# First raw Bass version of the two-layer graph network (hyperbolic layer, then concat-linear layer, each with residual and layernorm), streaming the transposed adjacency in 1024-row blocks with hand-placed semaphores

A Trainium2 kernel in raw Bass, reviewed for correctness before it was run.

## The reference

~~~python
import numpy as np
import jax
import jax.numpy as jnp
def _softmax(x, axis=-1):
    return jax.nn.softmax(x, axis=axis)
def _gelu(x):
    return jax.nn.gelu(x, approximate=True)
def _silu(x):
    return jax.nn.silu(x)
def _sigmoid(x):
    return jax.nn.sigmoid(x)
def _layernorm(x, axis=-1, eps=1e-05):
    m = jnp.mean(x, axis=axis, keepdims=True)
    v = jnp.var(x, axis=axis, keepdims=True)
    return (x - m) / jnp.sqrt(v + eps)
def _scatter_add(tgt, idx, src, axis=0):
    return tgt.at[idx].add(src)
def _segment_sum(src, seg, n):
    return jax.ops.segment_sum(src, seg, n)
kernel_name = 'mk_adj_resnorm_d2_adj_r2_3b35c4'
def setup_inputs(seed: int=0):
    np.random.seed(seed)
    _w = jnp.asarray
    def _rec_inputs():
        import jax
        import jax.numpy as jnp
        _gk = jax.random.key(seed)
        x = -6.503e-05 + 0.07158 * jax.random.normal(jax.random.fold_in(_gk, 1), (8192, 128), jnp.float32)
        _a = jax.random.bernoulli(jax.random.fold_in(_gk, 2), 0.000244141, (8192, 8192))
        _a = jnp.logical_or(_a, jnp.eye(8192, dtype=bool))
        _af = _a.astype(jnp.float32)
        _af = _af / jnp.maximum(_af.sum(-1, keepdims=True), 1.0)
        adj = _af
        return (x, adj)
    x, adj = _rec_inputs()
    def _L0_gnn_setup():
        import jax, jax.numpy as jnp
        import numpy as np
        EPS = 1e-05
        MIN_NORM = 1e-15
        def _norm(x):
            return jnp.maximum(jnp.linalg.norm(x, axis=-1, keepdims=True), MIN_NORM)
        def _artanh(x):
            return jnp.arctanh(jnp.clip(x, -1.0 + EPS, 1.0 - EPS))
        def expmap0(u):
            un = _norm(u)
            return jnp.tanh(un) * u / un
        def logmap0(y):
            yn = _norm(y)
            return _artanh(yn) * y / yn
        def mobius_matvec(W, x):
            mx = x @ W
            xn = _norm(x)
            mxn = _norm(mx)
            res = jnp.tanh(mxn / xn * _artanh(xn)) * mx / mxn
            zero = jnp.all(mx == 0.0, axis=-1, keepdims=True)
            return jnp.where(zero, 0.0, res)
        def mobius_scalar_mul(r, x):
            xn = _norm(x)
            return jnp.tanh(r * _artanh(xn)) * x / xn
        def _clamp_abs(x, eps=1e-10):
            return jnp.where(x >= 0.0, jnp.maximum(x, eps), jnp.minimum(x, -eps))
        key = jax.random.key(seed)
        k1, k2, k3 = jax.random.split(key, 3)
        N, D_IN, D_OUT = (4096, 128, 128)
        AVG_DEG = 64.0
        v = 0.1 * jax.random.normal(k1, (N, D_IN), dtype=jnp.float32)
        X = expmap0(v)
        mask = (jax.random.uniform(k2, (N, N)) < AVG_DEG / N).astype(jnp.float32)
        mask = mask + jnp.eye(N, dtype=jnp.float32)
        A_hat = mask / mask.sum(-1, keepdims=True)
        W = jax.random.uniform(k3, (D_IN, D_OUT), dtype=jnp.float32)
        return {'X': X, 'A_hat': A_hat, 'W': W}
    _L0_gnn_all = _L0_gnn_setup()
    _L0_gnn_in = {k: v for k, v in _L0_gnn_all.items() if k in ('W',)}
    del _L0_gnn_all
    def _L1_gnn_setup():
        import jax, jax.numpy as jnp
        import numpy as np
        IN_DIM = 128
        OUT_DIM = 128
        N = 8192
        key = jax.random.key(seed)
        k_x, k_adj, k_w, k_b = jax.random.split(key, 4)
        x = jax.random.normal(k_x, (N, IN_DIM), dtype=jnp.float32)
        adj = jax.random.uniform(k_adj, (N, N), dtype=jnp.float32)
        bound = 1.0 / np.sqrt(2 * IN_DIM)
        W = jax.random.uniform(k_w, (OUT_DIM, 2 * IN_DIM), dtype=jnp.float32, minval=-bound, maxval=bound)
        b = jax.random.uniform(k_b, (OUT_DIM,), dtype=jnp.float32, minval=-bound, maxval=bound)
        return {'x': x, 'adj': adj, 'W': W, 'b': b}
    _L1_gnn_all = _L1_gnn_setup()
    _L1_gnn_in = {k: v for k, v in _L1_gnn_all.items() if k in ('W', 'b')}
    del _L1_gnn_all
    return {'x': x, 'adj': adj, 'L0_gnn_W': _L0_gnn_in['W'], 'L1_gnn_W': _L1_gnn_in['W'], 'L1_gnn_b': _L1_gnn_in['b']}
def reference(x, adj, L0_gnn_W, L1_gnn_W, L1_gnn_b):
    import jax
    import jax.numpy as jnp
    def _L0_gnn_ref(X, A_hat, W):
        import jax, jax.numpy as jnp
        import numpy as np
        EPS = 1e-05
        MIN_NORM = 1e-15
        def _norm(x):
            return jnp.maximum(jnp.linalg.norm(x, axis=-1, keepdims=True), MIN_NORM)
        def _artanh(x):
            return jnp.arctanh(jnp.clip(x, -1.0 + EPS, 1.0 - EPS))
        def expmap0(u):
            un = _norm(u)
            return jnp.tanh(un) * u / un
        def logmap0(y):
            yn = _norm(y)
            return _artanh(yn) * y / yn
        def mobius_matvec(W, x):
            mx = x @ W
            xn = _norm(x)
            mxn = _norm(mx)
            res = jnp.tanh(mxn / xn * _artanh(xn)) * mx / mxn
            zero = jnp.all(mx == 0.0, axis=-1, keepdims=True)
            return jnp.where(zero, 0.0, res)
        def mobius_scalar_mul(r, x):
            xn = _norm(x)
            return jnp.tanh(r * _artanh(xn)) * x / xn
        def _clamp_abs(x, eps=1e-10):
            return jnp.where(x >= 0.0, jnp.maximum(x, eps), jnp.minimum(x, -eps))
        XW = mobius_matvec(W, X)
        sq = jnp.sum(XW * XW, axis=-1, keepdims=True)
        gamma = 2.0 / jnp.maximum(1.0 - sq, EPS)
        nominator = A_hat @ (gamma * XW)
        denominator = _clamp_abs(A_hat @ (gamma - 1.0))
        two_mean = nominator / denominator
        m = mobius_scalar_mul(0.5, two_mean)
        r = A_hat.sum(-1, keepdims=True)
        AXW = mobius_scalar_mul(r, m)
        return expmap0(jax.nn.relu(logmap0(AXW)))
    def _L1_gnn_ref(x, adj, W, b):
        import jax, jax.numpy as jnp
        import numpy as np
        IN_DIM = 128
        OUT_DIM = 128
        N = 8192
        h_N = jnp.matmul(adj, x)
        h_cat = jnp.concatenate([x, h_N], axis=-1)
        out = jnp.maximum(jnp.einsum('nd,od->no', h_cat, W) + b, 0.0)
        return out
    x = _layernorm(x + _L0_gnn_ref(x, adj, L0_gnn_W), axis=-1)
    x = _layernorm(x + _L1_gnn_ref(x, adj, L1_gnn_W, L1_gnn_b), axis=-1)
    return x
_drawn_inputs = setup_inputs
def setup_inputs(seed=0):
    import zlib
    import numpy as np
    out = dict(_drawn_inputs(seed))
    spreads = {}
    factors = {}
    for name, (base, spread) in spreads.items():
        noise = np.random.default_rng([zlib.crc32(name.encode()), seed]).standard_normal(out[name].shape)
        drawn = base * np.exp(spread * noise) if base else spread * noise
        out[name] = jnp.asarray(drawn.astype(out[name].dtype))
    for name, factor in factors.items():
        out[name] = (out[name] * factor).astype(out[name].dtype)
    return out
~~~

## The kernel

A first version; none has passed the check yet.

The kernel computes both graph layers in one launch. It streams the transposed adjacency block by block and multiplies it in float32r with a hi/lo split of both operands, to keep near-fp32 accuracy. While row block i of the first layer is accumulated, the columns whose layer-1 input already exists are also fed to the second layer, so that only the upper triangle and row 0 are read a second time. SP loads, ACT rounds the high parts, DVE makes the low parts and the row epilogues, PE multiplies and transposes, and Pool handles residual tiles and stores, all tied together by counting semaphores.

~~~python
from contextlib import ExitStack
import numpy as np
import concourse.bass as bass
from concourse import mybir
F32 = mybir.dt.float32
F32R = mybir.dt.float32r
BF16 = mybir.dt.bfloat16
ALU = mybir.AluOpType
ACT = mybir.ActivationFunctionType
X_AXIS = mybir.AxisListType.X
P = 128
N = 8192
D = 128
BLOCK = 1024
NB = N // BLOCK
TPB = BLOCK // P
NT = N // P
GT = 2
GROUPS = TPB // GT
BANK = 512
HALVES = BLOCK // BANK
SPLIT_SLOTS = 2
EXT = 4
EPS = 1e-5
MIN_NORM_SQ = 1e-30
DEN_EPS = 1e-10
CLIP = float(np.float32(1.0) - np.float32(EPS))
ATANH_CLIP = float(np.arctanh(np.float64(np.float32(CLIP))))
SERIES_BELOW = 0.25
SERIES = [1.0 / 15, 1.0 / 13, 1.0 / 11, 1.0 / 9, 1.0 / 7, 1.0 / 5, 1.0 / 3]
CHUNK_TILES = BANK // P
CHUNKS = NT // CHUNK_TILES
SETUP_SLICE = 8
def build(nc, adj_t, x, x_t, w0, w1_t, bias, out):
    with ExitStack() as ctx:
        def sb(name, shape, dt=F32):
            return ctx.enter_context(nc.sbuf_tensor(name, shape, dt))
        def ps(name, shape):
            return ctx.enter_context(nc.psum_tensor(name, shape, F32))
        def sem(name):
            return ctx.enter_context(nc.semaphore(name))
        feats = sb("feats", [P, 2, NT, D])
        partial = sb("partial", [P, NB, BLOCK])
        raw = sb("raw", [P, GROUPS, GT, BLOCK])
        a_hi = sb("a_hi", [P, SPLIT_SLOTS, GT, BLOCK], F32R)
        a_lo = sb("a_lo", [P, SPLIT_SLOTS, GT, BLOCK], F32R)
        f_hi = sb("f_hi", [P, SPLIT_SLOTS, 2, GT, D], F32R)
        f_lo = sb("f_lo", [P, SPLIT_SLOTS, 2, GT, D], F32R)
        f_ext = sb("f_ext", [P, SPLIT_SLOTS, GT, P], F32R)
        extras = sb("extras", [P, NT, EXT], F32R)
        sums_t = sb("sums_t", [P, BLOCK])
        ext_t = sb("ext_t", [EXT, BLOCK])
        x_res = sb("x_res", [P, TPB, D])
        big_a = sb("big_a", [P, TPB, D])
        big_b = sb("big_b", [P, TPB, D])
        x1_t = sb("x1_t", [P, BLOCK])
        y_out = sb("y_out", [P, TPB, D])
        w0_sb = sb("w0_sb", [P, D])
        w1_sb = sb("w1_sb", [P, 2, D])
        bias_sb = sb("bias_sb", [1, D])
        ones_row = sb("ones_row", [1, P])
        ident = sb("ident", [P, P])
        zeros = sb("zeros", [P, BANK], BF16)
        ext_rows = sb("ext_rows", [P, TPB, EXT])
        st = sb("st", [P, 16, TPB])
        st0 = sb("st0", [P, 8, NT])
        x_rows = feats[:, 1]
        x_cols = partial[:].rearrange("p a b -> p (a b)")
        p_l0 = ps("p_l0", [P, BLOCK])
        p_ext = ps("p_ext", [P, BLOCK])
        p_l1 = ps("p_l1", [P, BLOCK])
        p_misc = ps("p_misc", [P, BLOCK])
        banks = [t[:, h * BANK:(h + 1) * BANK] for t in (p_l0, p_ext, p_l1, p_misc) for h in range(HALVES)]
        misc_rows = p_misc[:].rearrange("p (t d) -> p t d", d=D)
        ident_zeroed = sem("ident_zeroed")
        ident_ready = sem("ident_ready")
        consts_ready = sem("consts_ready")
        weights_landed = sem("weights_landed")
        x_rows_landed = sem("x_rows_landed")
        x_cols_landed = sem("x_cols_landed")
        mx_ready = sem("mx_ready")
        mx_copied = sem("mx_copied")
        setup_ratio = sem("setup_ratio")
        setup_norms_sq = sem("setup_norms_sq")
        setup_norms = sem("setup_norms")
        setup_log = sem("setup_log")
        setup_angle = sem("setup_angle")
        setup_tanh = sem("setup_tanh")
        feats_ready = sem("feats_ready")
        raw_landed = [sem(f"raw_landed{s}") for s in range(GROUPS)]
        split_slot_free = sem("split_slot_free")
        f_hi_ready = sem("f_hi_ready")
        f_ready = sem("f_ready")
        a_hi_ready = sem("a_hi_ready")
        a_lo_ready = sem("a_lo_ready")
        sums_ready = sem("sums_ready")
        l0_copied = sem("l0_copied")
        ext_copied = sem("ext_copied")
        partial_copied = sem("partial_copied")
        rows_ready = sem("rows_ready")
        ext_read = sem("ext_read")
        mean_norm_sq = sem("mean_norm_sq")
        mean_norm = sem("mean_norm")
        ratio_ready = sem("ratio_ready")
        log_ready = sem("log_ready")
        relu_norm_sq = sem("relu_norm_sq")
        relu_norm = sem("relu_norm")
        relu_tanh = sem("relu_tanh")
        var0_ready = sem("var0_ready")
        std0_ready = sem("std0_ready")
        x1_ready = sem("x1_ready")
        x_res_landed = sem("x_res_landed")
        x1_staged = sem("x1_staged")
        x1t_ready = sem("x1t_ready")
        x1t_copied = sem("x1t_copied")
        hn_copied = sem("hn_copied")
        linear_ready = sem("linear_ready")
        linear_read = sem("linear_read")
        var1_ready = sem("var1_ready")
        std1_ready = sem("std1_ready")
        y_ready = sem("y_ready")
        y_stored = sem("y_stored")
        dve_step = sem("dve_step")
        class Steps:
            def __init__(self, base=0):
                self.base, self.n = base, 0
            def done(self, dve, instruction):
                self.n += 1
                instruction.then_inc(dve_step, 1)
                dve.wait_ge(dve_step, self.base + self.n)
        def wide(stat, width=D):
            return stat.unsqueeze(2).to_broadcast([P, stat.shape[1], width])
        def artanh(dve, steps, c, ratio_out, ratio_sem):
            num, den = ratio_out
            steps.done(dve, nc.vector.tensor_scalar(den, c, -1.0, 1.0, ALU.mult, ALU.add))
            steps.done(dve, nc.vector.reciprocal(den, den))
            steps.done(dve, nc.vector.tensor_scalar(num, c, 1.0, None, ALU.add))
            nc.vector.tensor_tensor(num, num, den, ALU.mult).then_inc(ratio_sem, 1)
        def artanh_end(dve, steps, c, log, t1, t2, result):
            steps.done(dve, nc.vector.tensor_tensor(t1, c, c, ALU.mult))
            steps.done(dve, nc.vector.tensor_scalar(t2, t1, SERIES[0], SERIES[1], ALU.mult, ALU.add))
            for coefficient in SERIES[2:] + [1.0]:
                steps.done(dve, nc.vector.tensor_tensor(t2, t2, t1, ALU.mult))
                steps.done(dve, nc.vector.tensor_scalar(t2, t2, coefficient, None, ALU.add))
            steps.done(dve, nc.vector.tensor_tensor(t2, t2, c, ALU.mult))
            steps.done(dve, nc.vector.tensor_scalar(log, log, 0.5, None, ALU.mult))
            steps.done(dve, nc.vector.tensor_tensor(t2, t2, log, ALU.subtract))
            steps.done(dve, nc.vector.tensor_scalar(t1, c, SERIES_BELOW, None, ALU.is_lt))
            steps.done(dve, nc.vector.tensor_tensor(t2, t2, t1, ALU.mult))
            steps.done(dve, nc.vector.tensor_tensor(result, log, t2, ALU.add))
        def centre(dve, steps, rows, square, mean, var, var_sem):
            steps.done(dve, nc.vector.tensor_reduce(mean, rows, X_AXIS, ALU.add))
            steps.done(dve, nc.vector.tensor_scalar(mean, mean, 1.0 / D, None, ALU.mult))
            steps.done(dve, nc.vector.tensor_tensor(rows, rows, wide(mean), ALU.subtract))
            steps.done(dve, nc.vector.tensor_tensor(square, rows, rows, ALU.mult))
            steps.done(dve, nc.vector.tensor_reduce(var, square, X_AXIS, ALU.add))
            nc.vector.tensor_scalar(var, var, 1.0 / D, EPS, ALU.mult, ALU.add).then_inc(var_sem, 1)
        def down(top, k):
            return k * -1 + top
        def visit_1a(i, j):
            return i * (2 * NB - 2) + j * 2
        def visit_1b(i, j):
            return i * (2 * NB - 2) + j * 2 + 2 * NB
        def visit_2a(j):
            return j * 2 + 2 * NB * NB
        def visit_2b(u, v):
            return u * (u + 1) + v * 2 + 2 * NB * (NB + 1)
        block = ctx.enter_context(nc.Block())
        @block.sync
        def _(sp):
            x_view = x.rearrange("(t p) d -> p t d", p=P)
            sp.dma_start(w0_sb[:], w0).then_inc(weights_landed, 16)
            for c in range(4):
                cols = slice(c * (N // 4), (c + 1) * (N // 4))
                sp.dma_start(x_cols[:, cols], x_t[:, cols]).then_inc(x_cols_landed, 16)
                sp.wait_ge(x_cols_landed, 16 * (c + 1))
            sp.dma_start(x_rows, x_view).then_inc(x_rows_landed, 16)
            sp.dma_start(w1_sb[:], w1_t.rearrange("(c p) o -> p c o", p=P)).then_inc(weights_landed, 16)
            sp.dma_start(bias_sb[:], bias).then_inc(weights_landed, 16)
            def load(i, j, n2):
                for g in range(GROUPS):
                    sp.wait_ge(a_lo_ready, n2 * (TPB // 2) + GT * (g + 1) - TPB)
                    sp.dma_start(raw[:, g], adj_t[i, j, g]).then_inc(raw_landed[g], 16)
            for g in range(GROUPS):
                sp.dma_start(raw[:, g], adj_t[0, 0, g]).then_inc(raw_landed[g], 16)
            with sp.Fori(1, NB) as j:
                load(0, j, visit_1a(0, j))
            with sp.Fori(1, NB) as i:
                with sp.Fori(i, NB) as j:
                    load(i, j, visit_1a(i, j))
                with sp.Fori(0, i) as j:
                    load(i, j, visit_1b(i, j))
            with sp.Fori(0, NB) as j:
                load(0, j, visit_2a(j))
            with sp.Fori(0, NB - 1) as u:
                with sp.Fori(0, u + 1) as v:
                    load(down(NB - 1, u), down(NB - 1, v), visit_2b(u, v))
        @block.gpsimd
        def _(pool):
            nc.gpsimd.memset(ident[:], 0.0).then_inc(ident_zeroed, 1)
            nc.gpsimd.memset(zeros[:], 0.0).then_inc(consts_ready, 1)
            nc.gpsimd.memset(ones_row[:], 1.0).then_inc(consts_ready, 1)
            pool.wait_ge(ident_zeroed, 1)
            nc.gpsimd.affine_select(out=ident[:], in_=ident[:], compare_op=ALU.not_equal, fill=1.0, base=0,
                                    pattern=[[-1, P]], channel_multiplier=1).then_inc(ident_ready, 1)
            x_view = x.rearrange("(b t p) d -> b p t d", p=P, t=TPB)
            pool.dma_start(x_res[:], x_view[0]).then_inc(x_res_landed, 16)
            with pool.Fori(1, NB) as i:
                pool.wait_ge(x1_ready, i)
                pool.dma_start(x_res[:], x_view[i]).then_inc(x_res_landed, 16)
            y_view = out.rearrange("(b t p) d -> b p t d", p=P, t=TPB)
            def stage_x1(i):
                nc.gpsimd.tensor_copy(x_res[:], feats[:, 1, bass.ds(i * TPB, TPB)]).then_inc(x1_staged, 1)
            pool.wait_ge(x1_ready, NB)
            stage_x1(0)
            pool.wait_ge(x1t_ready, 1)
            stage_x1(NB - 1)
            pool.wait_ge(y_ready, 1)
            pool.dma_start(y_view[0], y_out[:]).then_inc(y_stored, 16)
            with pool.Fori(2, NB) as s:
                pool.wait_ge(x1t_ready, s)
                stage_x1(down(NB, s))
                pool.wait_ge(y_ready, s)
                pool.dma_start(y_view[down(NB + 1, s)], y_out[:]).then_inc(y_stored, 16)
            pool.wait_ge(y_ready, NB)
            pool.dma_start(y_view[1], y_out[:]).then_inc(y_stored, 16)
            pool.wait_ge(y_stored, 16 * NB)
        @block.tensor
        def _(pe):
            pe.sem_inc(split_slot_free, SPLIT_SLOTS)
            pe.wait_ge(ident_ready, 1)
            pe.wait_ge(consts_ready, 2)
            pe.wait_ge(weights_landed, 16)
            for c in range(CHUNKS):
                if c % (CHUNKS // 4) == 0:
                    pe.wait_ge(x_cols_landed, 16 * (c // (CHUNKS // 4) + 1))
                if c >= len(banks):
                    pe.wait_ge(mx_copied, c - len(banks) + 1)
                for t in range(CHUNK_TILES):
                    mm = pe.matmul(banks[c % len(banks)][:, t * D:(t + 1) * D],
                                   x_cols[:, (c * CHUNK_TILES + t) * P:(c * CHUNK_TILES + t + 1) * P],
                                   w0_sb[:], start=True, stop=True)
                mm.then_inc(mx_ready, 1)
            def products(acc, stationary, moving, start):
                for h in range(HALVES):
                    mm = pe.matmul(acc[:, h * BANK:(h + 1) * BANK], stationary,
                                   moving[:, h * BANK:(h + 1) * BANK],
                                   start=start, stop=False, skip_group_check=True)
                return mm
            def visit(n2, layer0, layer1, first=False):
                for g in range(GROUPS):
                    s = g % SPLIT_SLOTS
                    group = n2 * (GROUPS // 2) + g
                    pe.wait_ge(f_ready, group * 2 + 2)
                    for t in range(GT):
                        pe.wait_ge(a_lo_ready, group * GT + (t + 1))
                        start = first and g == 0 and t == 0
                        hi, lo = a_hi[:, s, t], a_lo[:, s, t]
                        if layer0:
                            products(p_l0, f_hi[:, s, 0, t], hi, start)
                            products(p_l0, f_hi[:, s, 0, t], lo, False)
                            products(p_l0, f_lo[:, s, 0, t], hi, False)
                            products(p_ext, f_ext[:, s, t], hi, start)
                            mm = products(p_ext, f_ext[:, s, t], lo, False)
                        if layer1:
                            products(p_l1, f_hi[:, s, 1, t], hi, start and not layer0)
                            products(p_l1, f_hi[:, s, 1, t], lo, False)
                            mm = products(p_l1, f_lo[:, s, 1, t], hi, False)
                    mm.then_inc(split_slot_free, 1)
            def open_l1():
                for h in range(HALVES):
                    pe.matmul(p_l1[:, h * BANK:(h + 1) * BANK], zeros[:, 0:P], zeros[:],
                              start=True, stop=False, skip_group_check=True)
            def close():
                pe.matmul(p_l0[:, 0:1], zeros[:, 0:P], zeros[:, 0:1], start=False, stop=False,
                          skip_group_check=True).then_inc(sums_ready, 1)
            def turn_rows(i):
                pe.wait_ge(l0_copied, i + 1)
                pe.wait_ge(ext_copied, i + 1)
                pe.wait_ge(partial_copied, i + 1)
                for t in range(TPB):
                    pe.transpose(misc_rows[:, t], sums_t[:, t * P:(t + 1) * P], ident[:])
                for t in range(TPB):
                    mm = pe.transpose(p_l1[:, t * EXT:(t + 1) * EXT], ext_t[:, t * P:(t + 1) * P],
                                      ident[0:EXT, 0:EXT])
                mm.then_inc(rows_ready, 1)
            pe.wait_ge(mx_copied, CHUNKS)
            visit(0, True, False, first=True)
            with pe.Fori(1, NB) as j:
                visit(visit_1a(0, j), True, False)
            close()
            with pe.Fori(1, NB - 1) as i:
                turn_rows(i - 1)
                visit(visit_1a(i, i), True, False, first=True)
                with pe.Fori(i + 1, NB) as j:
                    visit(visit_1a(i, j), True, False)
                pe.wait_ge(ext_read, i)
                open_l1()
                with pe.Fori(0, i) as j:
                    visit(visit_1b(i, j), True, True)
                close()
            i = NB - 1
            turn_rows(i - 1)
            visit(visit_1a(i, i), True, False, first=True)
            pe.wait_ge(ext_read, i)
            open_l1()
            with pe.Fori(0, i) as j:
                visit(visit_1b(i, j), True, True)
            close()
            def turn_x1(s):
                pe.wait_ge(hn_copied, s + 1)
                pe.wait_ge(x1_staged, s + 1)
                for t in range(TPB):
                    mm = pe.transpose(p_misc[:, t * P:(t + 1) * P], x_res[:, t], ident[:])
                mm.then_inc(x1t_ready, 1)
            def linear(s):
                pe.wait_ge(x1t_copied, s + 1)
                for t in range(TPB):
                    o = misc_rows[:, t]
                    pe.matmul(o, x1_t[:, t * P:(t + 1) * P], w1_sb[:, 0], start=True, stop=False)
                    pe.matmul(o, sums_t[:, t * P:(t + 1) * P], w1_sb[:, 1], start=False, stop=False)
                    mm = pe.matmul(o, ones_row[:], bias_sb[:], start=False, stop=True)
                mm.then_inc(linear_ready, 1)
            turn_rows(NB - 1)
            pe.wait_ge(ext_read, NB)
            pe.wait_ge(weights_landed, 48)
            visit(visit_2a(0), False, True, first=True)
            with pe.Fori(1, NB) as j:
                visit(visit_2a(j), False, True)
            close()
            turn_x1(0)
            visit(visit_2b(0, 0), False, True, first=True)
            linear(0)
            close()
            with pe.Fori(1, NB - 1) as u:
                turn_x1(u)
                visit(visit_2b(u, 0), False, True, first=True)
                linear(u)
                with pe.Fori(1, u + 1) as v:
                    visit(visit_2b(u, v), False, True)
                close()
            turn_x1(NB - 1)
            linear(NB - 1)
        @block.scalar
        def _(act):
            act.wait_ge(x_rows_landed, 16)
            for c in range(CHUNKS):
                act.wait_ge(mx_ready, c + 1)
                nc.scalar.activation(feats[:, 0, c * CHUNK_TILES:(c + 1) * CHUNK_TILES],
                                     banks[c % len(banks)].rearrange("p (t d) -> p t d", d=D),
                                     ACT.Copy).then_inc(mx_copied, 1)
            act.wait_ge(setup_norms_sq, 1)
            nc.scalar.activation(st0[:, 0:2], st0[:, 0:2], ACT.Sqrt).then_inc(setup_norms, 1)
            act.wait_ge(setup_ratio, 1)
            nc.scalar.activation(st0[:, 3], st0[:, 3], ACT.Ln).then_inc(setup_log, 1)
            act.wait_ge(setup_angle, 1)
            nc.scalar.activation(st0[:, 3], st0[:, 3], ACT.Tanh).then_inc(setup_tanh, 1)
            def split(n2, j, g, layer0, layer1, x1_blocks):
                s = g % SPLIT_SLOTS
                group = n2 * (GROUPS // 2) + g
                act.wait_ge(split_slot_free, group + 1)
                tiles = bass.ds(j * TPB + g * GT, GT)
                if layer0 and not layer1:
                    act.wait_ge(feats_ready, j + 1)
                    nc.scalar.activation(f_hi[:, s, 0], feats[:, 0, tiles], ACT.Copy).then_inc(f_hi_ready, 1)
                elif layer1 and not layer0:
                    act.wait_ge(x1_ready, x1_blocks)
                    nc.scalar.activation(f_hi[:, s, 1], feats[:, 1, tiles], ACT.Copy).then_inc(f_hi_ready, 1)
                else:
                    act.wait_ge(x1_ready, x1_blocks)
                    nc.scalar.activation(f_hi[:, s], feats[:, :, tiles], ACT.Copy).then_inc(f_hi_ready, 1)
                act.wait_ge(raw_landed[g], n2 * 8 + 16)
                for t in range(GT):
                    nc.scalar.activation(a_hi[:, s, t], raw[:, g, t], ACT.Copy).then_inc(a_hi_ready, 1)
            def visit(n2, j, layer0, layer1, hooks=(), x1_blocks=None):
                for g in range(GROUPS):
                    split(n2, j, g, layer0, layer1, j + 1 if x1_blocks is None else x1_blocks)
                    if g < len(hooks):
                        hooks[g]()
            def copy_l0(i):
                act.wait_ge(sums_ready, i + 1)
                nc.scalar.activation(sums_t[:], p_l0[:], ACT.Copy).then_inc(l0_copied, 1)
            def post_a(i):
                act.wait_ge(mean_norm_sq, i + 1)
                nc.scalar.activation(st[:, 3], st[:, 3], ACT.Sqrt).then_inc(mean_norm, 1)
            def post_b(i):
                act.wait_ge(ratio_ready, i + 1)
                nc.scalar.activation(st[:, 5], st[:, 5], ACT.Ln).then_inc(log_ready, 1)
                act.wait_ge(relu_norm_sq, i + 1)
                nc.scalar.activation(st[:, 8], st[:, 8], ACT.Sqrt).then_inc(relu_norm, 1)
                act.wait_ge(relu_norm, i + 1)
                nc.scalar.activation(st[:, 9], st[:, 8], ACT.Tanh).then_inc(relu_tanh, 1)
                act.wait_ge(var0_ready, i + 1)
                nc.scalar.activation(st[:, 11], st[:, 11], ACT.Sqrt).then_inc(std0_ready, 1)
            def nothing():
                pass
            with act.Fori(0, NB) as j:
                visit(visit_1a(0, j), j, True, False)
            def first_1(i):
                visit(visit_1a(i, i), i, True, False,
                      [nothing, lambda: copy_l0(i - 1), nothing, lambda: post_a(i - 1)])
            with act.Fori(1, NB - 1) as i:
                first_1(i)
                with act.Fori(i + 1, NB) as j:
                    visit(visit_1a(i, j), j, True, False)
                post_b(i - 1)
                with act.Fori(0, i) as j:
                    visit(visit_1b(i, j), j, True, True)
            i = NB - 1
            first_1(i)
            post_b(i - 1)
            with act.Fori(0, i) as j:
                visit(visit_1b(i, j), j, True, True)
            def copy_x1t(s):
                act.wait_ge(x1t_ready, s + 1)
                nc.scalar.activation(x1_t[:], p_misc[:], ACT.Copy).then_inc(x1t_copied, 1)
            def end_root(s):
                act.wait_ge(var1_ready, s + 1)
                nc.scalar.activation(st[:, 13], st[:, 13], ACT.Sqrt).then_inc(std1_ready, 1)
            visit(visit_2a(0), 0, False, True,
                  [nothing, lambda: copy_l0(NB - 1), nothing, lambda: post_a(NB - 1)])
            post_b(NB - 1)
            with act.Fori(1, NB) as j:
                visit(visit_2a(j), j, False, True)
            visit(visit_2b(0, 0), NB - 1, False, True, [nothing, lambda: copy_x1t(0)])
            with act.Fori(1, NB - 1) as u:
                visit(visit_2b(u, 0), NB - 1, False, True,
                      [lambda: end_root(u - 1), lambda: copy_x1t(u)], x1_blocks=NB)
                with act.Fori(1, u + 1) as v:
                    visit(visit_2b(u, v), down(NB - 1, v), False, True, x1_blocks=NB)
            end_root(NB - 2)
            copy_x1t(NB - 1)
            end_root(NB - 1)
        @block.vector
        def _(dve):
            nc.vector.memset(f_ext[:].bitcast(F32), 0.0)
            setup = Steps()
            x_norm_sq, mx_norm_sq = st0[:, 0], st0[:, 1]
            dve.wait_ge(x_rows_landed, 16)
            slices = NT // SETUP_SLICE
            for c in range(slices):
                tiles = slice(c * SETUP_SLICE, (c + 1) * SETUP_SLICE)
                setup.done(dve, nc.vector.tensor_tensor(big_a[:], x_rows[:, tiles], x_rows[:, tiles], ALU.mult))
                setup.done(dve, nc.vector.tensor_reduce(x_norm_sq[:, tiles], big_a[:], X_AXIS, ALU.add))
            for c in range(slices):
                tiles = slice(c * SETUP_SLICE, (c + 1) * SETUP_SLICE)
                dve.wait_ge(mx_copied, (c + 1) * SETUP_SLICE // CHUNK_TILES)
                mx = feats[:, 0, tiles]
                setup.done(dve, nc.vector.tensor_tensor(big_a[:], mx, mx, ALU.mult))
                setup.done(dve, nc.vector.tensor_reduce(mx_norm_sq[:, tiles], big_a[:], X_AXIS, ALU.add))
            setup.done(dve, nc.vector.tensor_copy(st0[:, 2], mx_norm_sq))
            nc.vector.tensor_scalar(st0[:, 0:2], st0[:, 0:2], MIN_NORM_SQ, None, ALU.max).then_inc(setup_norms_sq, 1)
            dve.wait_ge(setup_norms, 1)
            x_norm, mx_norm = st0[:, 0], st0[:, 1]
            setup.done(dve, nc.vector.tensor_scalar(st0[:, 4], x_norm, CLIP, None, ALU.min))
            artanh(dve, setup, st0[:, 4], (st0[:, 3], st0[:, 5]), setup_ratio)
            dve.wait_ge(setup_log, 1)
            artanh_end(dve, setup, st0[:, 4], st0[:, 3], st0[:, 5], st0[:, 6], st0[:, 3])
            setup.done(dve, nc.vector.reciprocal(st0[:, 5], x_norm))
            setup.done(dve, nc.vector.tensor_tensor(st0[:, 5], st0[:, 5], mx_norm, ALU.mult))
            nc.vector.tensor_tensor(st0[:, 3], st0[:, 3], st0[:, 5], ALU.mult).then_inc(setup_angle, 1)
            setup.done(dve, nc.vector.reciprocal(st0[:, 7], mx_norm))
            dve.wait_ge(setup_tanh, 1)
            scale, sq, gamma, g1 = st0[:, 3], st0[:, 4], st0[:, 6], st0[:, 7]
            setup.done(dve, nc.vector.tensor_tensor(scale, scale, st0[:, 7], ALU.mult))
            setup.done(dve, nc.vector.tensor_tensor(sq, scale, scale, ALU.mult))
            setup.done(dve, nc.vector.tensor_tensor(sq, sq, st0[:, 2], ALU.mult))
            setup.done(dve, nc.vector.tensor_scalar(sq, sq, -1.0, 1.0, ALU.mult, ALU.add))
            setup.done(dve, nc.vector.tensor_scalar(sq, sq, EPS, None, ALU.max))
            setup.done(dve, nc.vector.reciprocal(gamma, sq))
            setup.done(dve, nc.vector.tensor_scalar(gamma, gamma, 2.0, None, ALU.mult))
            setup.done(dve, nc.vector.tensor_tensor(scale, scale, gamma, ALU.mult))
            setup.done(dve, nc.vector.tensor_scalar(g1, gamma, -1.0, None, ALU.add))
            setup.done(dve, nc.vector.tensor_copy(extras[:, :, 0], g1))
            setup.done(dve, nc.vector.tensor_tensor(extras[:, :, 1], g1, extras[:, :, 0].bitcast(F32), ALU.subtract))
            setup.done(dve, nc.vector.tensor_scalar(extras[:, :, 2], g1, 0.0, 1.0, ALU.mult, ALU.add))
            setup.done(dve, nc.vector.tensor_scalar(extras[:, :, 3], g1, 0.0, None, ALU.mult))
            for j in range(NB):
                tiles = slice(j * TPB, (j + 1) * TPB)
                nc.vector.tensor_tensor(feats[:, 0, tiles], feats[:, 0, tiles], wide(scale[:, tiles]),
                                        ALU.mult).then_inc(feats_ready, 1)
            def split(n2, j, g, layer0, layer1):
                s = g % SPLIT_SLOTS
                group = n2 * (GROUPS // 2) + g
                tiles = bass.ds(j * TPB + g * GT, GT)
                dve.wait_ge(f_hi_ready, group + 1)
                which = slice(0 if layer0 else 1, 2 if layer1 else 1)
                for w in range(which.start, which.stop):
                    low = nc.vector.tensor_tensor(f_lo[:, s, w], feats[:, w, tiles],
                                                  f_hi[:, s, w].bitcast(F32), ALU.subtract)
                    if w == which.start:
                        low.then_inc(f_ready, 1 if layer0 else 2)
                if layer0:
                    low = nc.vector.tensor_copy(f_ext[:, s, :, 0:EXT], extras[:, tiles].bitcast(F32))
                    low.then_inc(f_ready, 1)
                for t in range(GT):
                    dve.wait_ge(a_hi_ready, group * GT + (t + 1))
                    nc.vector.tensor_tensor(a_lo[:, s, t], raw[:, g, t], a_hi[:, s, t].bitcast(F32),
                                            ALU.subtract).then_inc(a_lo_ready, 1)
            def visit(n2, j, layer0, layer1, hooks=()):
                for g in range(GROUPS):
                    split(n2, j, g, layer0, layer1)
                    if g < len(hooks):
                        hooks[g]()
            def copy_sums(i, layer1):
                dve.wait_ge(sums_ready, i + 1)
                nc.vector.tensor_copy(ext_t[:], p_ext[0:EXT, :]).then_inc(ext_copied, 1)
                if layer1:
                    nc.vector.tensor_copy(partial[:, i], p_l1[:]).then_inc(partial_copied, 1)
                else:
                    nc.vector.memset(partial[:, i], 0.0).then_inc(partial_copied, 1)
            den, weight, sign, norm, clipped, log, t1, t2, relu_sq, tanh, mean, std = (st[:, c] for c in range(12))
            def read_ext(i):
                dve.wait_ge(rows_ready, i + 1)
                nc.vector.tensor_copy(ext_rows[:], p_l1[:, 0:TPB * EXT].rearrange("p (t e) -> p t e", e=EXT))\
                    .then_inc(ext_read, 1)
            def post_a(i, steps):
                dve.wait_ge(ext_read, i + 1)
                steps.done(dve, nc.vector.tensor_tensor(den, ext_rows[:, :, 0], ext_rows[:, :, 1], ALU.add))
                steps.done(dve, nc.vector.tensor_scalar(sign, den, 0.0, None, ALU.is_ge))
                steps.done(dve, nc.vector.tensor_scalar(sign, sign, 2.0, -1.0, ALU.mult, ALU.add))
                steps.done(dve, nc.vector.tensor_tensor(den, den, sign, ALU.mult))
                steps.done(dve, nc.vector.tensor_scalar(den, den, DEN_EPS, None, ALU.max))
                steps.done(dve, nc.vector.tensor_tensor(den, den, sign, ALU.mult))
                steps.done(dve, nc.vector.reciprocal(den, den))
                steps.done(dve, nc.vector.tensor_tensor(big_a[:], misc_rows, wide(den), ALU.mult))
                steps.done(dve, nc.vector.tensor_tensor(big_b[:], big_a[:], big_a[:], ALU.mult))
                steps.done(dve, nc.vector.tensor_reduce(norm, big_b[:], X_AXIS, ALU.add))
                nc.vector.tensor_scalar(norm, norm, MIN_NORM_SQ, None, ALU.max).then_inc(mean_norm_sq, 1)
            def post_b(i, steps):
                dve.wait_ge(mean_norm, i + 1)
                steps.done(dve, nc.vector.tensor_scalar(clipped, norm, CLIP, None, ALU.min))
                artanh(dve, steps, clipped, (log, t1), ratio_ready)
                dve.wait_ge(log_ready, i + 1)
                artanh_end(dve, steps, clipped, log, t1, t2, log)
                r = ext_rows[:, :, 2]
                steps.done(dve, nc.vector.tensor_scalar(sign, r, 0.0, None, ALU.is_ge))
                steps.done(dve, nc.vector.tensor_scalar(sign, sign, 2.0, -1.0, ALU.mult, ALU.add))
                steps.done(dve, nc.vector.tensor_tensor(weight, r, sign, ALU.mult))
                steps.done(dve, nc.vector.tensor_tensor(weight, weight, log, ALU.mult))
                steps.done(dve, nc.vector.tensor_scalar(weight, weight, 0.5, ATANH_CLIP, ALU.mult, ALU.min))
                steps.done(dve, nc.vector.reciprocal(t1, norm))
                steps.done(dve, nc.vector.tensor_tensor(weight, weight, t1, ALU.mult))
                steps.done(dve, nc.vector.tensor_tensor(weight, weight, sign, ALU.mult))
                steps.done(dve, nc.vector.tensor_tensor(big_a[:], big_a[:], wide(weight), ALU.mult))
                steps.done(dve, nc.vector.tensor_scalar(big_a[:], big_a[:], 0.0, None, ALU.max))
                steps.done(dve, nc.vector.tensor_tensor(big_b[:], big_a[:], big_a[:], ALU.mult))
                steps.done(dve, nc.vector.tensor_reduce(relu_sq, big_b[:], X_AXIS, ALU.add))
                nc.vector.tensor_scalar(relu_sq, relu_sq, MIN_NORM_SQ, None, ALU.max).then_inc(relu_norm_sq, 1)
                dve.wait_ge(relu_tanh, i + 1)
                steps.done(dve, nc.vector.reciprocal(t1, relu_sq))
                steps.done(dve, nc.vector.tensor_tensor(tanh, tanh, t1, ALU.mult))
                steps.done(dve, nc.vector.tensor_tensor(big_a[:], big_a[:], wide(tanh), ALU.mult))
                dve.wait_ge(x_res_landed, 16 * i + 16)
                steps.done(dve, nc.vector.tensor_tensor(big_a[:], big_a[:], x_res[:], ALU.add))
                centre(dve, steps, big_a[:], big_b[:], mean, std, var0_ready)
                dve.wait_ge(std0_ready, i + 1)
                steps.done(dve, nc.vector.reciprocal(t1, std))
                nc.vector.tensor_tensor(feats[:, 1, bass.ds(i * TPB, TPB)], big_a[:], wide(t1), ALU.mult)\
                    .then_inc(x1_ready, 1)
            def nothing():
                pass
            with dve.Fori(0, NB) as j:
                visit(visit_1a(0, j), j, True, False)
            POST_STEPS = 56
            def first_1(i, layer1, steps):
                visit(visit_1a(i, i), i, True, False,
                      [nothing, lambda: copy_sums(i - 1, layer1), lambda: read_ext(i - 1),
                       lambda: post_a(i - 1, steps)])
            def end_1(i):
                return Steps(setup.n + POST_STEPS * i)
            def check(steps, n):
                assert steps.n == n, (steps.n, n)
            with dve.Fori(1, 2) as i:
                steps = end_1(0)
                first_1(1, False, steps)
                with dve.Fori(2, NB) as j:
                    visit(visit_1a(1, j), j, True, False)
                post_b(0, steps)
                check(steps, POST_STEPS)
                visit(visit_1b(1, 0), 0, True, True)
            with dve.Fori(2, NB - 1) as i:
                steps = end_1(i - 1)
                first_1(i, True, steps)
                with dve.Fori(i + 1, NB) as j:
                    visit(visit_1a(i, j), j, True, False)
                post_b(i - 1, steps)
                with dve.Fori(0, i) as j:
                    visit(visit_1b(i, j), j, True, True)
            i = NB - 1
            steps = end_1(i - 1)
            first_1(i, True, steps)
            post_b(i - 1, steps)
            with dve.Fori(0, i) as j:
                visit(visit_1b(i, j), j, True, True)
            def add_sums(i, s):
                dve.wait_ge(sums_ready, NB + s + 1)
                nc.vector.tensor_tensor(sums_t[:], p_l1[:], partial[:, i], ALU.add).then_inc(hn_copied, 1)
            def end_a(i, s, steps):
                dve.wait_ge(linear_ready, s + 1)
                linear_steps = nc.vector.tensor_scalar(big_a[:], misc_rows, 0.0, None, ALU.max)
                linear_steps.then_inc(linear_read, 1)
                dve.wait_ge(linear_read, s + 1)
                steps.done(dve, nc.vector.tensor_tensor(big_a[:], big_a[:], feats[:, 1, bass.ds(i * TPB, TPB)],
                                                        ALU.add))
                centre(dve, steps, big_a[:], big_b[:], st[:, 12], st[:, 13], var1_ready)
            def end_b(s, steps, wait_store):
                dve.wait_ge(std1_ready, s + 1)
                steps.done(dve, nc.vector.reciprocal(st[:, 14], st[:, 13]))
                if wait_store:
                    dve.wait_ge(y_stored, 16 * s)
                nc.vector.tensor_tensor(y_out[:], big_a[:], wide(st[:, 14]), ALU.mult).then_inc(y_ready, 1)
            END_STEPS = 7
            def end_2(s):
                return Steps(setup.n + POST_STEPS * NB + END_STEPS * s)
            steps = end_1(NB - 1)
            visit(visit_2a(0), 0, False, True,
                  [nothing, lambda: (copy_sums(NB - 1, True), read_ext(NB - 1)), nothing,
                   lambda: post_a(NB - 1, steps)])
            post_b(NB - 1, steps)
            with dve.Fori(1, NB) as j:
                visit(visit_2a(j), j, False, True)
            visit(visit_2b(0, 0), NB - 1, False, True, [nothing, lambda: add_sums(0, 0)])
            steps = end_2(0)
            end_a(0, 0, steps)
            with dve.Fori(1, NB - 1) as u:
                steps = end_2(u - 1)
                steps.n = END_STEPS - 1
                visit(visit_2b(u, 0), NB - 1, False, True,
                      [lambda: end_b(u - 1, steps, True), lambda: add_sums(down(NB, u), u)])
                check(steps, END_STEPS)
                steps = end_2(u)
                end_a(down(NB, u), u, steps)
                check(steps, END_STEPS - 1)
                with dve.Fori(1, u + 1) as v:
                    visit(visit_2b(u, v), down(NB - 1, v), False, True)
            steps = end_2(NB - 2)
            steps.n = END_STEPS - 1
            end_b(NB - 2, steps, True)
            add_sums(1, NB - 1)
            steps = end_2(NB - 1)
            end_a(1, NB - 1, steps)
            end_b(NB - 1, steps, True)
def kernel(x, adj, L0_gnn_W, L1_gnn_W, L1_gnn_b):
    import concourse.bacc as bacc
    from concourse.bass_utils import run_bass_kernel_spmd
    x, adj, w0, w1, b = (np.asarray(a) for a in (x, adj, L0_gnn_W, L1_gnn_W, L1_gnn_b))
    adj_t = adj.reshape(NB, BLOCK, NB, GROUPS, GT, P).transpose(0, 2, 3, 5, 4, 1)
    arrays = {
        "adj_t": np.ascontiguousarray(adj_t),
        "x": np.ascontiguousarray(x),
        "x_t": np.ascontiguousarray(x.T),
        "w0": np.ascontiguousarray(w0),
        "w1_t": np.ascontiguousarray(w1.T),
        "bias": np.ascontiguousarray(b.reshape(1, D)),
    }
    nc = bacc.Bacc("TRN2", target_bir_lowering=False, num_devices=1)
    ins = [nc.dram_tensor(n, a.shape, F32, kind="ExternalInput").ap() for n, a in arrays.items()]
    out = nc.dram_tensor("out", (N, D), F32, kind="ExternalOutput").ap()
    build(nc, *ins, out)
    r = run_bass_kernel_spmd(nc, [arrays], core_ids=[0])
    return r.results[0]["out"]
~~~

## The check

The check is the build for the chip, then a run in the instruction-level simulator with its race detector on. The run must end, and the outputs must be finite and agree with the reference within bounds. The ways it can end:

A. it passes
B. a data race: two accesses to the same memory (SBUF, PSUM or DRAM) that nothing orders, a PSUM bank conflict among them
C. a semaphore race: a wait that different increments can meet, or an increment or clear that is not ordered with a wait and can change what the wait sees
D. deadlock or hang: instructions wait on each other for ever, whether the build finds the cycle, the simulator stops, or the run times out
E. NaN or inf turns up in an output or on the way
F. wrong values: finite, but they differ from the reference by more than the check allows
G. a read of memory that was never written or still holds another tile's data, or an access out of bounds
H. the build refuses the kernel: no space, an operand or instruction that the hardware rules do not allow, or a check of the builder such as low-precision accumulation
I. the chip stops the program with an error

## The review, before the run

**Visit numbering.** `visit_1a` gives 14i+2j, so (i,i) is 16i. `visit_1b` gives 14i+2j+16, `visit_2a` starts at 128 and `visit_2b` at 144. These are twice the running visit index on every engine, 100 visits in all. SP, PE, ACT and DVE walk the same order, and no `Fori` has zero trips.

**Streaming ring.**
- `raw[:, g]` is reloaded after `a_lo_ready` reaches 8(v-1)+2(g+1). That is the last DVE read, which itself follows the ACT read. Each g has its own `raw_landed` semaphore. Safe.
- `split_slot_free` starts at 2 and ACT waits for group+1, so group G-2 is finished. DVE inherits that order through `f_hi_ready`. Safe.
- `f_ready` rises by exactly 2 per group in all three layer modes. With both layers on, the second `f_lo` carries no increment, but the later `f_ext` copy on the same in-order engine does.

**PSUM.**
- The four tensors fill all 8 banks.
- `turn_rows` waits for `l0_copied`, `ext_copied` and `partial_copied`. `open_l1` follows `ext_read`.
- After DVE's reads of it in `post_a` or `end_a`, `p_misc` is rewritten only after `ext_copied` or `hn_copied`.
- Start flags clear each bank once per accumulation. The three-matmul linear groups finish one after another.

**Deadlock.** At a row change ACT and DVE can split g=0 and g=1 without PE. The copy hooks run after g=1, and that releases `turn_rows`. In phase 2a `read_ext` shares the g=1 hook, which meets PE's early `ext_read` wait. `sums_ready` reaches 8, then 9, then 16, matching `NB + s + 1`. `x1_staged` reaches 8 and `y_stored` reaches 128. No cycle found.

**DVE steps.** `post_a` has 10 and `post_b` has 46, which makes 56. `end_a` has 6 and `end_b` has 1, which makes 7. Both match the constants. Same-engine reads after writes are waited for.

**Space and initialisation.** SBUF adds up to 210,560 bytes per partition against about 212,992 usable, which is tight but fits. `x_cols` aliases `partial`, whose first new write follows `sums_ready`. `f_ext` is zeroed before its four live columns are filled.

**Numerics.** Clips, signs, the series below 0.25 and `ATANH_CLIP` follow the reference. `1 - sq` near 1e-5 magnifies rounding to a few percent of gamma on some rows, softened by the weighted mean and the layernorm.

**DMA semaphores.** Most are careful.
- Chunks of `x_cols` are serialised by `sp.wait_ge(x_cols_landed, 16 * (c + 1))`.
- Each `x_res` load follows the `x1_ready` that proves the previous one landed.
- Each `y_out` store follows a `y_stored` wait on DVE.

`weights_landed` is the exception, and it deserves the least trust. Three DMAs add 16 to it: `w0_sb`, `w1_sb` and `bias_sb`. PE reads `w0_sb` after `pe.wait_ge(weights_landed, 16)`. SP never waits for the `w0` load before issuing the other two. It waits only on `x_cols_landed`, which belongs to other transfers. PE sends nothing back to SP before that point either.

The Trainium skill's page "DMA: Bandwidth & Descriptors" says completions on one issuing engine are not FIFO. It also says two in-flight DMAs on one semaphore can satisfy a wait with a mixture of their increments. By the orders the code states, a count of 16 may therefore come from `w1` or `bias`, or from parts of several loads.

In simulated time `w0` will land many microseconds earlier, so values would be right and no data race need appear. A detector that compares orderings would still object. The later wait for 48 needs all three loads and is sound. A separate semaphore for `w0`, or an SP wait for 16 before the `w1` load, would close it.

**Builder doubts.** `f_ext` is zeroed through an F32 bitcast and then used as a float32r operand. `then_inc(f_ready, 2)` sits on a compute instruction. `u * (u + 1)` multiplies loop registers. `p_l1` groups are never stopped before transposes reuse the bank.

Chances: A 25%, B 6%, C 44%, D 4%, E 2%, F 5%, G 2%, H 11%, I 1%.

Forecast: C

## The result

The version passed the check.

## Why

The outcome shows that the run ended, the detector raised nothing and the values agreed. The reasons below come from reading the code. No variant with a part left out is shown.

**`weights_landed`.** This was the place the review distrusted. SP issues `sp.dma_start(w0_sb[:], w0)` first, then four `x_cols` chunks, each followed by `sp.wait_ge(x_cols_landed, 16 * (c + 1))`. The `w1_sb` and `bias_sb` loads come after all four waits.

Each chunk spans 128 partitions and 128 source rows, so by the Trainium skill's page "DMA: Bandwidth & Descriptors" it runs on all 16 DMA engines. That page also says each engine's semaphore increment is strongly ordered: it lands only after that engine's earlier writes. `w0` was queued earlier on SP's rings. A full count from chunk 0 therefore implies that `w0`'s data and increments have landed.

When `w1` is issued, `weights_landed` already stands at 16, all of it from `w0`. PE's wait for 16 has one possible source, and the wait for 48 needs all three loads. Issuing `w1` directly after `w0` would have broken this, because the two loads' increments could mix. Whether the detector uses this rule, assumes queue order or judges only the observed run is not settled.

**The raw ring.** With visit index v, n2 is 2v. SP waits for `a_lo_ready` at 8(v-1)+2(g+1), which is DVE's last read of `raw[:, g]` in the previous visit. ACT's read precedes it, because DVE waits on `a_hi_ready`. A constant smaller by one would let the load overwrite the group's second tile.

**Hook positions.** At a row change ACT and DVE can run only groups 0 and 1 of the new visit before PE frees a slot. PE's `turn_rows` waits for `l0_copied`, `ext_copied` and `partial_copied` before that visit's group 0. Those copies sit in the hook after g=1, so they are reachable. One hook later, DVE would need group 2, which needs PE to finish group 0, which needs the copies: a deadlock.

In phase 2a PE waits `pe.wait_ge(ext_read, NB)` before group 0. The code accordingly moves `read_ext(NB - 1)` into the g=1 hook. In phase 1 it may stay at g=2, since there PE waits for `ext_read` only before `open_l1`.

**PSUM reuse.** The eight banks are all taken. `p_l1` holds the turned extras until `pe.wait_ge(ext_read, i)`. After DVE reads `p_misc`, it is next written after `ext_copied` or `hn_copied`, both of which DVE signals after its last read; `linear` overwrites the turned x1 there only after ACT's `x1t_copied`. `open_l1` clears the banks once with a zero product, so the later `start=False` products add correctly.

**One increment for several writes.** `close()` signals from a `p_l0` matmul that follows every other product on PE. In a two-layer visit, the second `f_lo` write is covered by the later `f_ext` increment on DVE. Both rely on completion in program order on one engine, and the detector accepted them.

**DVE step counts.** `post_a` has 10 steps and `post_b` 46, matching `POST_STEPS = 56`. `end_a` has 6 and `end_b` 1, matching `END_STEPS = 7`. An added step with the constant unchanged would make later bases too low, so later waits would pass early. `check` guards this at build time in several places.

**Space and rules.** The tensors total 210,560 bytes per partition against about 212,992, so about 2,432 remain. The builder accepted the bitcasts, the increment of 2 and `u * (u + 1)`.

**Numerics.** For the features the hi/lo split keeps three of the four partial products; for the extras, whose high and low parts are separate columns of `f_ext`, all four are kept. The sensitive term is `1 - sq`, floored at 1e-5. The result stayed within the bounds, but the margin is not shown.

## On a chip

A chip run was not shown. The Trainium skill's page "ScalarE: Activation LUTs" gives table error budgets of 4 ULP for tanh and 65536 for sqrt, and `1 - sq` near 1e-5 magnifies an error in the tanh result; with no chip run shown, numerical agreement on the chip stays open. The `w0` ordering there rests on the strongly ordered semaphore write described under Why, not on anything this pass measured.

## The review in hindsight

The forecast was C and the version passed. The sentence "It waits only on `x_cols_landed`, which belongs to other transfers." is true as written. The step that went wrong is the conclusion drawn from it, that a count of 16 "may therefore come from `w1` or `bias`, or from parts of several loads." It assumed that a full count from a different transfer says nothing about `w0`.

The review cited the rule that completions on one issuing engine are not FIFO. That rule's example is a later transfer on one engine following an earlier one on sixteen. Here the later transfer, `x_t[:, cols]` into 128 partitions, uses all sixteen, and its increments are ordered behind earlier writes on each of them. Working out the engine count for chunk 0 would have answered the suspicion by the page's rule, though not the question of what the detector assumes.

It also cited the case of two in-flight transfers sharing a semaphore. Yet four full waits stand between issuing `w0` and issuing `w1`, so by that ordering those two are not in flight together.

The rest holds up: the visit numbering, ring, hook positions, step counts and SBUF total agree with the code. The builder doubts at the end did not lead to a refusal. The review also conceded that the values would be right and that no data race need appear, leaving the C forecast resting on an unshown detector rule.

## What to carry to other kernels

When several DMAs share a semaphore and a wait asks for less than the total, find where the later ones are issued and what the issuing engine waited for in between. On SP's or ACT's queue (HWDGE), a full count from a later transfer on the same queue covers an earlier one only if the later one uses every engine the earlier one used, so work out from both access patterns which engines each uses. A separate semaphore, or a wait on the earlier transfer's own full count before the next one is issued, does not depend on this. In a pipeline with few slots, count how many groups the producers can run while the consumer stands at a wait, and place every copy which that wait needs inside that count.
